# A change to a kernel

A Trainium2 kernel in raw Bass. Each change is traced through the code before it is run; then its result is given, and at the end why.

## The inputs

The reference program's inputs, by name, type and shape:

~~~text
L0_attn_x: float32 [8, 1024, 256]
L0_attn_A: float32 [256, 16, 16]
L0_attn_Bm: float32 [256, 16]
L0_attn_Cm: float32 [256, 16]
L0_attn_Dm: float32 [256]
L0_attn_ln_w: float32 [256]
L0_attn_ln_b: float32 [256]
L0_attn_W_out: float32 [256, 256]
L0_attn_b_out: float32 [256]
L0_ffn_router_weight: float32 [8, 256]
L0_ffn_correction_bias: float32 [8]
L0_ffn_w_gate: float32 [8, 256, 128]
L0_ffn_w_up: float32 [8, 256, 128]
L0_ffn_w_down: float32 [8, 128, 256]
L0_ffn_sw_gate: float32 [256, 128]
L0_ffn_sw_up: float32 [256, 128]
L0_ffn_sw_down: float32 [128, 256]
L1_attn_w_qkv: float32 [768, 256]
L1_attn_w_o: float32 [256, 256]
L1_ffn_wg: float32 [256, 8]
L1_ffn_w1: float32 [8, 256, 1024]
L1_ffn_b1: float32 [8, 1024]
L1_ffn_w2: float32 [8, 1024, 256]
L1_ffn_b2: float32 [8, 256]
~~~

## The kernel

This version passes the check below. Parts that the changes do not touch are left out, as marked.

~~~python
import concourse.bass as bass
from concourse import mybir
from contextlib import ExitStack
class Steps:
    def __init__(self, eng, sem):
        self.eng, self.sem, self.n, self.trip, self.per, self.base, self.first = eng, sem, 0, None, 0, 0, 0
    def mark(self, ins):
        ins.then_inc(self.sem, 1)
        self.n += 1
    def value(self):
        return self.n if self.trip is None else self.trip * self.per + (self.n - self.first * self.per)
    def settle(self):
# ... lines 13 to 24 left out
):
# ... lines 26 to 29 left out
    P = 128
    NB, S, D = x_in.shape
    TB = S // P
    NT = NB * TB
    N = NB * S
    ST = A_in.shape[1]
    CG = P // ST
    NG = D // CG
# ... lines 38 to 42 left out
    ROW = D + 2
    Q0 = 2 * NT + E
# ... lines 45 to 48 left out
    TR = 4
# ... lines 50 to 53 left out
    w2_v = w2_in.rearrange("e (k p) d -> e p k d", p=P)
    kpad = nc.dram_tensor("conv_kernels", [D, 2 * P], f32).ap()
    disp = nc.dram_tensor("dispatched", [TRASH + 2 * N, ROW], f32).ap()
    yexp = nc.dram_tensor("expert_rows", [2 * N + Q0 * P, D], f32).ap()
    y_h = yexp[0:2 * N, :].rearrange("(h t p k) d -> h p t k d", p=P, t=4, k=2)
    disp1 = disp[0:E * CAP, :].rearrange("(n t p) c -> n p t c", p=P, t=4)
    NBLK = E * CT // 4
    ctx = ExitStack()
    with ctx:
        def sb(name, shape, dt=f32, c=ctx):
            return c.enter_context(nc.sbuf_tensor(name, shape, dt))
        def pb(name, shape, dt=f32, c=ctx):
            return c.enter_context(nc.psum_tensor(name, shape, dt))
        sems = {}
        def sem(name):
            if name not in sems:
                sems[name] = ctx.enter_context(nc.semaphore(name))
            return sems[name]
        ident = sb("ident", [P, P])
        flip = sb("flip", [P, P])
        tri = sb("tri", [P, P], bf16)
        ones_b = sb("ones_b", [P, P], bf16)
        mask8 = sb("mask8", [P, CG])
        warm = sb("warm", [P, 1])
        half_neg = sb("half_neg", [P, TB])
        zeros = sb("zeros", [P, 2 * ROW])
        part = sb("part", [P, 1])
        w8 = sb("w8", [P, E])
        iota8 = sb("iota8", [P, E])
        cb = sb("cb", [P, E])
        rw = sb("rw", [P, DK, E])
        cols = sb("cols", [P, 16])
        gates = sb("gates", [P, NT, 2])
        slot_u = sb("slot_u", [P, NT, 2], u32)
        tile_e = sb("tile_e", [1, Q0], i32)
        ef = sb("ef", [P, Q0])
        vq = sb("vq", [P, Q0])
        tq = sb("tq", [P, Q0])
        mv = sb("mv", [P, 2, TB, 2])
        bst = sb("bst", [P, 2, TB, 6])
        vare = sb("vare", [P, 2, TB])
        rstd = sb("rstd", [P, 2, TB])
        cB = ExitStack()
        ub = sb("ub", [P, NG, 2 * P], f32, cB)
        vb = sb("vb", [P, NG, 2 * P], f32, cB)
        a_in = vb[:, :, 0:ST]
        pt = ub[:, :, P:2 * P]
        gt = ub[:, :, 0:NT]
        gm = ub[:, :, NT:2 * NT].rearrange("p (r c) t -> p r t c", c=CG)
        kev = vb[0:CG, :, 0:P]
        cB.close()
        yb = sb("yb", [P, NT, D])
        rdiff = sb("rdiff", [P, NT])
        valid1 = sb("valid1", [P, NT, 2])
        gates1 = sb("gates1", [P, NT, 2])
        vq1 = sb("vq1", [P, E * CT])
        tq1 = sb("tq1", [P, E * CT])
        idx = sb("idx", [P, 4])
        eidx = sb("eidx", [P, 2, 4, 1], u32)
        idf = sb("idf", [P, 2, 4])
        idxu = sb("idxu", [P, 4, 1], u32)
        cX = ExitStack()
        xn = sb("xn", [P, NT, ROW], f32, cX)
        sgu = sb("sgu", [P, DK, 2 * I], f32, cX)
        sdn = sb("sdn", [P, D], f32, cX)
        bo = sb("bo", [P, D], f32, cX)
        cW = ExitStack()
        xl = sb("xl", [P, 2, TB, D], f32, cW)
        cW.close()
        cW = ExitStack()
        q8 = sb("q8", [P, Q0, E], f32, cW)
        cW.close()
        cW = ExitStack()
        wgu = sb("wgu", [P, E * DK, 2 * I], f32, cW)
        cW.close()
        cE1 = ExitStack()
        yl = sb("yl", [P, 2, 4, 2, D], f32, cE1)
        cS = ExitStack()
        vv = sb("vv", [P, NG, P + 1], f32, cS)
        bcg = sb("bcg", [2 * NG, P], f32, cS)
        bc = sb("bc", [P, 2 * NG], f32, cS)
        bbd = sb("bbd", [P, NG, CG], f32, cS)
        dcg = sb("dcg", [CG, NG], f32, cS)
        cR = ExitStack()
        nst = sb("nst", [P, 2, TB, D], f32, cR)
        xt = sb("xt", [P, 2, 2, DK, P], f32, cR)
        cR.close()
        hs = sb("hs", [P, NG, NB, TB], f32, cS)
        cQ = ExitStack()
        rt = [sb(f"rt{i}", [P, NT, E], f32, cQ) for i in range(7)]
        mb = sb("mb", [P, NT, E], bf16, cQ)
        r1 = [sb(f"r1_{i}", [P, NT, 2], f32, cQ) for i in range(6)]
        iq = sb("iq", [P, Q0], f32, cQ)
        iq128 = sb("iq128", [P, Q0], f32, cQ)
        trq = sb("trq", [P, Q0], f32, cQ)
        nvq = sb("nvq", [P, Q0], f32, cQ)
        i64 = sb("i64", [P, NT], f32, cQ)
        se = [sb(f"se{i}", [P, E], f32, cQ) for i in range(6)]
        cQ.close()
        th = sb("th", [P, TR, CG, P], f32, cS)
        vst = sb("vst", [P, 2, P], f32, cS)
        hb = sb("hb", [P, 2, CG, NT], f32, cS)
# ... lines 156 to 195 left out
        oh1s = sb("oh1s", [P, NT, E], f32, cE)
        key1s = sb("key1s", [P, NT], f32, cE)
        pos1s = sb("pos1s", [P, NT], f32, cE)
        carry = sb("carry", [P, 2, E], f32, cE)
        one64 = sb("one64", [P, E * TB], f32, cE)
        slot1 = sb("slot1", [P, NT, 2], u32, cE)
        f64 = [sb(f"f64_{i}", [P, NT], f32, cE) for i in range(3)]
        g64 = z4[:, :, :].rearrange("p a d -> p (a d)")[:, 0:NT * E].rearrange("p (t e) -> p t e", e=E)
# ... lines 204 to 228 left out
        bank = [pb(f"bank{i}", [P, 512]) for i in range(8)]
# ... lines 230 to 238 left out
        def before(n):
            lv, g, gr = chunks[n]
            own = [i for i, g0, gr0 in level(lv - 1) if g0 < g + gr] if lv else []
# ... lines 242 to 254 left out
        def _(sp):
            sp.dma_start(bcg[0:NG, :], Bm_in.rearrange("(g l) n -> g (l n)", l=CG)).then_inc(sem("state_in"), 16)
            sp.dma_start(bcg[NG:2 * NG, :], Cm_in.rearrange("(g l) n -> g (l n)", l=CG)).then_inc(sem("state_in"), 16)
            sp.dma_start(cb[:, :], cb_in.partition_broadcast(P)).then_inc(sem("cb_in"), 16)
            with nc.allow_non_contiguous_dma(reason="small"):
# ... lines 260 to 263 left out
                with sp.Fori(0, NB // 2) as t:
# ... lines 265 to 267 left out
                sp.dma_start(dcg[:, :], Dm_in.rearrange("(g l) -> l g", l=CG)).then_inc(sem("dcg_in"), 16)
# ... lines 269 to 273 left out
                with sp.Fori(0, Q0 // 2) as j:
# ... lines 275 to 278 left out
                sp.dma_start(kpad[:, 0:P].rearrange("(g l) j -> l g j", l=CG), kev[:, :, :]).then_inc(sem("kpad_in"), 16)
# ... lines 280 to 283 left out
                toep = bass.AP(kpad.tensor, 0, [[CG * 2 * P, NG], [1, P], [2 * P, CG], [1, P]])
                for r in range(TR):
                    sp.dma_start(th[:, r, :, :], toep[r]).then_inc(sem(f"th_in{r}"), 16)
                with sp.Fori(1, NG // TR) as t:
                    for r in range(TR):
                        sp.wait_ge(sem("y_ps"), t * TR + (r - TR + 1))
                        sp.dma_start(th[:, r, :, :], toep[ds(t * TR + r, 1)].rearrange("o s l i -> s (o l) i")).then_inc(sem(f"th_in{r}"), 16)
# ... lines 291 to 298 left out
                with sp.Fori(1, Q0 // 8) as t:
# ... lines 300 to 312 left out
                with sp.Fori(1, NB) as t:
# ... lines 314 to 325 left out
                with sp.Fori(1, NBLK // 2) as n:
                    for r in range(2):
                        rows(n * 2 + r, r, False)
                sp.wait_ge(sem("f_stored"), 1)
                def out_load(t, r):
                    sp.dma_start(ol[:, r, :, :, :], y_h[ds(t * 2 + r, 1)].rearrange("o p t k d -> p (o t) k d")).then_inc(sem(f"ol_in{r}"), 16)
                for r in range(2):
                    out_load(0, r)
                with sp.Fori(1, NB) as t:
                    for r in range(2):
                        sp.wait_ge(sem("oo"), t * 2 + (r - 1))
                        out_load(t, r)
        @block.gpsimd
        def _(pool):
            for j, (ap, v) in enumerate(((ident, 0.0), (flip, 0.0), (tri, 1.0), (ones_b, 1.0), (mask8, 1.0), (half_neg, -0.5), (zeros, 0.0))):
                last = nc.gpsimd.memset(ap[:, :], v)
                if ap is zeros:
                    last.then_inc(sem("zeros"), 1)
                else:
                    last.then_inc(sem("consts0"), 1)
            pool.wait_ge(sem("consts0"), 6)
            nc.gpsimd.affine_select(out=ident[:, :], in_=ident[:, :], compare_op=ALU.not_equal, fill=1.0, base=0,
                                    pattern=[[-1, P]], channel_multiplier=1).then_inc(sem("consts"), 1)
            nc.gpsimd.affine_select(out=flip[:, :], in_=flip[:, :], compare_op=ALU.not_equal, fill=1.0, base=1 - P,
                                    pattern=[[1, P]], channel_multiplier=1).then_inc(sem("consts"), 1)
            nc.gpsimd.affine_select(out=tri[:, :], in_=tri[:, :], compare_op=ALU.is_gt, fill=0.0, base=0,
                                    pattern=[[1, P]], channel_multiplier=-1).then_inc(sem("consts"), 1)
            nc.gpsimd.affine_select(out=mask8[:, :], in_=mask8[:, :], compare_op=ALU.is_ge, fill=0.0, base=0,
                                    pattern=[[-ST, CG]], channel_multiplier=1).then_inc(sem("consts"), 1)
            pool.wait_ge(sem("consts"), 4)
            nc.gpsimd.affine_select(out=mask8[:, :], in_=mask8[:, :], compare_op=ALU.is_gt, fill=0.0, base=ST,
                                    pattern=[[ST, CG]], channel_multiplier=-1).then_inc(sem("consts"), 1)
            io = dict(allow_small_or_imprecise_dtypes=True)
            nc.gpsimd.iota(part[:, :], [[0, 1]], base=0, channel_multiplier=1, **io).then_inc(sem("consts"), 1)
            nc.gpsimd.iota(iota8[:, :], [[1, E]], base=0, channel_multiplier=0, **io).then_inc(sem("consts"), 1)
            nc.gpsimd.iota(w8[:, :], [[-1, E]], base=E, channel_multiplier=0, **io).then_inc(sem("consts"), 1)
            nc.gpsimd.iota(xn[:, :, D:D + 1], [[2 * P, NT], [0, 1]], base=0, channel_multiplier=2, **io).then_inc(sem("consts"), 1)
            for b in range(NB):
                pool.wait_ge(sem("ln0_var"), b + 1)
                nc.gpsimd.tensor_tensor(rstd[:, b % 2, :], vare[:, b % 2, :], half_neg[:, :], ALU.pow).then_inc(sem("ln0_rstd"), 1)
            pool.wait_ge(sem("logits0"), 1)
            pool.wait_ge(sem("xn_done"), NB)
            nc.gpsimd.iota(iq[:, :], [[1, Q0]], base=0, channel_multiplier=0, **io).then_inc(sem("iotas"), 1)
# ... lines 369 to 375 stand in the diff
            for i in range(NT):
                for k in range(2):
                    nc.gpsimd.indirect_dma_start(disp, bass.IndirectOffsetOnAxis(ap=slot_u[:, i, k:k + 1], axis=0),
                                                 xn[:, i, :], None).then_inc(sem("dispatched0"), 16)
            pool.wait_ge(sem("dispatched0"), 16 * 2 * NT)
            pool.sem_inc(sem("scattered0"), 1)
            with pool.Fori(0, Q0 // 8) as t:
                for r in range(2):
                    pool.wait_ge(sem("e_idxu"), t * 2 + (r + 1))
                    for a in range(4):
                        pool.wait_ge(sem("ey"), t * 8 + (4 * r + a + 1))
                        pool.sem_inc(sem("pool_passed"), 1)
                        nc.gpsimd.indirect_dma_start(yexp, bass.IndirectOffsetOnAxis(ap=eidx[:, r, a, :], axis=0), ey[:, r, a, :], None).then_inc(sem(f"e_out{r}"), 16)
            for r in range(2):
                pool.wait_ge(sem(f"e_out{r}"), 64 * (Q0 // 8))
            pool.sem_inc(sem("e_stored"), 1)
            nc.gpsimd.memset(one64[:, :], 1.0).then_inc(sem("consts1"), 1)
            nc.gpsimd.memset(carry[:, :, :], 0.0).then_inc(sem("consts1"), 1)
            nc.gpsimd.iota(f64[2][:, :], [[P, NT]], base=TRASH, channel_multiplier=1, **io).then_inc(sem("consts1"), 1)
            nc.gpsimd.iota(t128[:, :, :], [[0, E], [P, CT]], base=0, channel_multiplier=1, **io).then_inc(sem("consts1"), 1)
            nc.gpsimd.iota(tq1[:, :], [[P, E * CT]], base=2 * N, channel_multiplier=1, **io).then_inc(sem("consts1"), 1)
            nc.gpsimd.iota(ef[:, 0:E * CT], [[1, E], [0, CT]], base=0, channel_multiplier=0, **io).then_inc(sem("consts1"), 1)
            def pows(k, n):
                pool.wait_ge(sem(("z_var", "x1_var")[k]), n + 1)
                nc.gpsimd.tensor_tensor(erstd[:, k, :], evar[:, k, :], half_neg[:, 0:4], ALU.pow).then_inc(sem(("z_rstd", "x1_rstd")[k]), 1)
            def put1(b, half):
                pool.wait_ge(sem("slot1"), b + 1)
                for i in range(b * TB + half * 4, b * TB + half * 4 + 4):
                    nc.gpsimd.indirect_dma_start(disp, bass.IndirectOffsetOnAxis(ap=slot1[:, i, 0:1], axis=0),
                                                 xn[:, i, :], None).then_inc(sem("dispatched1"), 16)
            pows(0, 0)
            for n in range(2 * NB):
                pool.wait_ge(sem("xg_in"), 16 * (n + 1))
                nc.gpsimd.tensor_tensor(xg[:, :, :], xg[:, :, :], xn[:, 4 * n:4 * n + 4, 0:D], ALU.add).then_inc(sem("xg_sum"), 1)
                if n >= 5:
                    put1((n - 5) // 2, (n - 5) % 2)
                if n + 1 < 2 * NB:
                    pows(0, n + 1)
                pows(1, n)
            for n in range(2 * NB - 1, 2 * NB + 4):
                put1((n - 4) // 2, n % 2)
            pool.wait_ge(sem("slot1_second"), 1)
            for i in range(NT):
                nc.gpsimd.indirect_dma_start(disp, bass.IndirectOffsetOnAxis(ap=slot1[:, i, 1:2], axis=0),
                                             xn[:, i, :], None).then_inc(sem("dispatched1"), 16)
            pool.wait_ge(sem("dispatched1"), 16 * 2 * NT)
# ... lines 422 to 461 left out
            with pool.Fori(0, E // 2 - 1) as t:
# ... lines 463 to 468 left out
        @block.scalar
        def _(act):
            with nc.allow_non_contiguous_dma(reason="rows of a state matrix"):
                act.dma_start(a_in, A_in.rearrange("(g l) n m -> (l n) g m", l=CG)).then_inc(sem("state_in"), 16)
            act.wait_ge(sem("consts"), 9)
            for c in range(NG // 4):
                act.wait_ge(sem("at_ps"), c + 1)
                nc.scalar.activation(vb[:, 4 * c:4 * c + 4, P:], bank[3 + c % 2][:, :].rearrange("p (g m) -> p g m", g=4), ACT.Copy).then_inc(sem("at_bd"), 1)
            act.wait_ge(sem("v0"), 1)
            nc.scalar.activation(vb[:, :, P - 1:P], bank[7][:, 2 * NG:3 * NG].unsqueeze(2), ACT.Copy).then_inc(sem("v_first"), 1)
            def ln_part(b, h):
                if h == TB // 2:
                    act.wait_ge(sem("ln0_rows"), b + 1)
                    nc.scalar.activation(xn[:, b * TB:(b + 1) * TB, 0:D], nst[:, b % 2, :, :], ACT.Copy).then_inc(sem("xn_done"), 1)
                else:
                    n = b * TB // 2 + h
                    act.wait_ge(sem("tp_ready"), n + 1)
                    if n >= 2:
                        act.wait_ge(sem("xt_used"), n - 1)
                    nc.scalar.activation(xt[:, h % 2, :, :, :], view(h % 2, "p (a c m) -> p a c m", a=2, c=DK), ACT.Copy).then_inc(sem("xt_ready"), 1)
            def store_chunk(n):
                lv, g, gr = chunks[n]
                m = 1 << lv
                if n == level(LV - 1)[0][0]:
                    act.wait_ge(sem("v_done"), n)
                    nc.scalar.activation(vv[:, :, m:P], vb[:, :, m:P], ACT.Copy).then_inc(sem("v_half"), 1)
                    nc.scalar.activation(vv[:, :, P:P + 1], bc[:, NG:2 * NG].unsqueeze(2), ACT.Copy).then_inc(sem("v_half"), 1)
                to = vb if lv < LV - 1 else vv
                ps = bank[4 + 2 * (n % 2)][:, 0:gr * (m + P)].rearrange("p (g w) -> p g w", g=gr)
                act.wait_ge(sem("v_ps"), n + 1)
                nc.scalar.activation(to[:, g:g + gr, P - 2 * m:P - m], ps[:, :, 0:m], ACT.Copy)
                nc.scalar.activation(vb[:, g:g + gr, P:], ps[:, :, m:], ACT.Copy).then_inc(sem("v_done"), 1)
            for what, i, h in plan:
                if what == "chunk":
                    store_chunk(i)
                else:
                    ln_part(i, h)
                if (what, i, h) == ("ln", NB - 1, LNP - 1):
                    act.wait_ge(sem("logits0"), 1)
                    act.wait_ge(sem("xn_done"), NB)
                    nc.scalar.activation(rt[0][:, :, :], view(2, "p (a c) -> p a c", c=E), ACT.Sigmoid).then_inc(sem("sig0"), 1)
            for c in range(NG // 4):
                act.wait_ge(sem("k_ps"), c + 1)
                nc.scalar.activation(kev[:, 4 * c:4 * c + 4, :], bank[3 + c % 2][0:CG, :].rearrange("p (g j) -> p g j", g=4), ACT.Copy).then_inc(sem("k_out"), 1)
# ... lines 513 to 521 stand in the diff
                    act.wait_ge(sem("y_ps"), g - 1)
                    act.sem_inc(sem("act_passed"), 1)
                nc.scalar.activation(vst[:, r:r + 1, :], vv[:, ds(g, 1), 0:P], ACT.Copy).then_inc(sem("vst"), 1)
            def store_y(g, r):
                act.wait_ge(sem("y_ps"), g + 1)
                act.sem_inc(sem("act_passed"), 1)
# ... lines 528 to 534 stand in the diff
            for r in range(2):
                store_y(NG - 2 + r, r)
            nc.scalar.activation(warm[:, :], part[:, :], ACT.Silu).then_inc(sem("warm"), 1)
            def expert0(q, r, parts=(0, 1, 2)):
                if 0 in parts:
                    act.wait_ge(sem("eT_ps"), q + 1)
                    if not isinstance(q, int) or q >= 2:
                        act.wait_ge(sem("eg_ps"), q - 1)
                    nc.scalar.activation(eT[:, r, :, :], bank[r][:, 0:DK * P].rearrange("p (k m) -> p k m", k=DK), ACT.Copy).then_inc(sem("eT"), 1)
                if 1 in parts and (not isinstance(q, int) or q >= 1):
                    act.wait_ge(sem("eg_ps"), q)
                    if not isinstance(q, int) or q >= 3:
                        act.wait_ge(sem("eh"), q - 2)
                    nc.scalar.activation(esg[:, 1 - r, :], bank[3 - r][:, 0:I], ACT.Silu).then_inc(sem("esg"), 1)
                if 2 in parts and (not isinstance(q, int) or q >= 2):
                    act.wait_ge(sem("ehT_ps"), q - 1)
                    if not isinstance(q, int) or q >= 4:
                        act.wait_ge(sem("ey_ps"), q - 3)
                    nc.scalar.activation(ehT[:, r, :], bank[4 + r][:, 0:P], ACT.Copy).then_inc(sem("ehT"), 1)
            for q in range(8):
                expert0(q, q % 2)
            with act.Fori(1, Q0 // 8) as t:
                for a in range(8):
                    expert0(t * 8 + a, a % 2)
            expert0(Q0, Q0 % 2, (1, 2))
            expert0(Q0 + 1, (Q0 + 1) % 2, (2,))
            def end_copy(n):
                if not isinstance(n, int) or n >= 1:
                    act.wait_ge(sem("xT_ps"), n)
                    act.wait_ge(sem("xs4"), n)
                act.sem_inc(sem("act_passed"), 1)
                nc.scalar.activation(xs4[:, :, :], xn[:, ds(n * 4, 4), 0:D], ACT.Copy).then_inc(sem("xs4"), 1)
            def end_xT(n):
                act.wait_ge(sem("xT_ps"), n + 1)
                if not isinstance(n, int) or n >= 1:
                    act.wait_ge(sem("gu4_ps"), n)
                for k in range(DK):
                    nc.scalar.activation(xT4[:, k, :], bank[k][:, :], ACT.Copy).then_inc(sem("xT4"), 1)
            def end_gelu(n):
                act.wait_ge(sem("zT_ps"), n + 1)
                if not isinstance(n, int) or n >= 1:
                    act.wait_ge(sem("o_ps"), n)
                for k in range(DK):
                    nc.scalar.activation(gT4[:, k, :], bank[k][:, :], ACT.Gelu, bias=cols[:, 2 + k:3 + k],
# ... lines 579 to 584 left out
            def end_rows(n):
                act.wait_ge(sem("n4"), n + 1)
                act.sem_inc(sem("act_passed"), 1)
                nc.scalar.activation(xn[:, ds(n * 4, 4), 0:D], n4[:, :, :], ACT.Copy).then_inc(sem("xn1"), 1)
            def end_nT(n, b, r):
                for j in range(2):
# ... lines 591 to 595 left out
                    for k in range(DK):
                        nc.scalar.activation(nT[:, j, k, :], bank[6][:, k * 2 * P:(k + 1) * 2 * P], ACT.Copy,
# ... lines 598 to 618 left out
            with act.Fori(1, NB - 1) as b:
# ... lines 620 to 627 left out
            def high(n):
                act.wait_ge(sem("fT_ps"), n + 1)
                act.wait_ge(sem("h_ps"), n * HK)
                for k in range(DK):
                    nc.scalar.activation(fTh[:, k, :], bank[k][:, :], ACT.Copy).then_inc(sem("fTh"), 1)
# ... lines 633 to 639 left out
            for k in range(DK):
                nc.scalar.activation(fTh[:, k, :], bank[k][:, :], ACT.Copy).then_inc(sem("fTh"), 1)
# ... lines 642 to 647 left out
            with act.Fori(0, E - 1) as e:
# ... lines 649 to 658 left out
            with act.Fori(0, NB) as t:
# ... lines 660 to 664 left out
        def _(pe):
# ... lines 666 to 668 left out
            def turn(b, h):
# ... lines 670 to 674 left out
                for a in range(2):
                    for c in range(DK):
                        last = nc.tensor.transpose(bank[h % 2][:, (a * DK + c) * P:(a * DK + c + 1) * P],
                                                   nst[:, b % 2, 2 * h + a, c * P:(c + 1) * P], ident[:, :])
# ... lines 679 to 695 left out
            def double(n):
                lv, g0, gr = chunks[n]
# ... lines 698 to 702 left out
                for side, mat, cols_, done in ((0, vb, ub, "u_ps"), (1, ub, vb, "v_ps")):
                    wm = m if side == 0 and lv == LV - 1 else w
                    for i in range(gr):
                        last = nc.tensor.matmul(bank[3 + 2 * (n % 2) + side][:, i * w:i * w + wm], mat[:, g0 + i, P:],
                                                cols_[:, g0 + i, P - m:P - m + wm], start=True, stop=True)
                    last.then_inc(sem(done), 1)
            pe.wait_ge(sem("state_in"), 48)
            nc.tensor.transpose(bank[7][:, 0:2 * NG], bcg[:, :], ident[0:2 * NG, 0:2 * NG]).then_inc(sem("bc_ps"), 1)
            pe.wait_ge(sem("a_bd"), 1)
            for c in range(NG // 4):
                if c >= 2:
                    pe.wait_ge(sem("at_bd"), c - 1)
                for g in range(4):
                    last = nc.tensor.transpose(bank[3 + c % 2][:, g * P:(g + 1) * P], ub[:, 4 * c + g, P:], ident[:, :])
                last.then_inc(sem("at_ps"), 1)
            pe.wait_ge(sem("bc"), 1)
            for g in range(NG):
                last = nc.tensor.matmul(bank[7][:, 2 * NG + g:2 * NG + g + 1], ub[:, g, P:], bc[:, NG + g:NG + g + 1], start=True, stop=True)
            last.then_inc(sem("v0"), 1)
            pe.wait_ge(sem("at_bd"), NG // 4)
            pe.wait_ge(sem("v_first"), 1)
            for what, i, h in plan:
                if what == "ln":
                    ln_part(i, h)
                    continue
                if i == RANKS_BEFORE:
                    pe.wait_ge(sem("chosen0"), 1)
                    nc.tensor.matmul(bank[0][:, :], tri[:, :], mb[:, :, :].rearrange("p a e -> p (a e)"), start=True, stop=True)
                    nc.tensor.matmul(bank[1][:, :], ones_b[:, :], mb[:, :, :].rearrange("p a e -> p (a e)"), start=True, stop=True).then_inc(sem("ranks0"), 1)
                double(i)
            for side in "uv":
                pe.wait_ge(sem(side + "_done"), len(chunks))
            pe.wait_ge(sem("v_half"), 2)
            for c in range(NG // 4):
                if c >= 2:
                    pe.wait_ge(sem("k_out"), c - 1)
                for g in range(4):
                    gg = 4 * c + g
                    last = nc.tensor.matmul(bank[3 + c % 2][0:CG, g * P:(g + 1) * P], bbd[:, gg, :], vv[:, gg, 1:P + 1], start=True, stop=True)
                last.then_inc(sem("k_ps"), 1)
            for c in range(NG // 4):
                if c >= 2:
                    pe.wait_ge(sem("pt"), c - 1)
                for g in range(4):
                    last = nc.tensor.transpose(bank[5 + c % 2][:, g * P:(g + 1) * P], ub[:, 4 * c + g, 0:P], ident[:, :])
                last.then_inc(sem("pt_ps"), 1)
# ... lines 749 to 769 stand in the diff
                    pe.wait_ge(sem("vst"), t * 2 + (r + 1))
                    pe.wait_ge(sem("hb"), t * 2 + (r + 1))
                    if not isinstance(t, int) or t:
                        pe.wait_ge(sem("y_done"), t * 2 + (r - 1))
                    nc.tensor.matmul(bank[6 + r][:, :], vst[:, r, :], hb[:, r, :, :].rearrange("p l i -> p (l i)"),
                                     start=True, stop=False, skip_group_check=True)
                    pe.wait_ge(sem(f"th_in{2 * h2 + r}"), u * 16 + 16)
                    for l in range(CG):
                        last = nc.tensor.matmul(bank[6 + r][:, l * NT:(l + 1) * NT], th[:, 2 * h2 + r, l, :],
# ... lines 779 to 787 stand in the diff
            for j in range(3):
                for kd in range(DK):
                    for ko in range(DK):
                        last = nc.tensor.transpose(bank[j][:, kd * D + ko * P:kd * D + (ko + 1) * P],
                                                   wraw[:, j, ko, kd * P:(kd + 1) * P], ident[:, :])
                last.then_inc(sem("wT_ps"), 1)
            pe.wait_ge(sem("wT"), 3)
            pe.wait_ge(sem("y_done"), NG)
            pe.wait_ge(sem("wgu_in"), 32)
            pe.wait_ge(sem("wdn_in"), 16)
            def expert_registers(name):
                regs = [pe.alloc_register(f"{name}{i}") for i in range(3 + 8)]
                def read(t, a):
                    pe.reg_load(regs[a + 3], tile_e[0:1, ds(t * 8 + a, 1)])
                def value(a):
                    return bass.RuntimeValue.of_register_unchecked(regs[a + 3], min_val=0, max_val=E - 1)
                return regs, read, value
            def turn0(q, a, w):
                r = a % 2
                if a % 4 == 0:
                    pe.wait_ge(sem(f"er_in{a // 4}"), w)
                if not isinstance(q, int) or q >= 2:
                    pe.wait_ge(sem("eT"), q - 1)
                for k in range(DK):
                    last = nc.tensor.transpose(bank[r][:, k * P:(k + 1) * P], er[:, a // 4, a % 4, k * P:(k + 1) * P], ident[:, :])
                last.then_inc(sem("eT_ps"), 1)
            def up0(q, r, e):
                pe.wait_ge(sem("eT"), q + 1)
                if not isinstance(q, int) or q >= 2:
                    pe.wait_ge(sem("eh"), q - 1)
                for k in range(DK):
                    w = wgu[:, :, :].rearrange("p (e k) i -> p e (k i)", k=DK)[:, ds(e, 1), k * 2 * I:(k + 1) * 2 * I]
                    last = nc.tensor.matmul(bank[2 + r][:, 0:2 * I], eT[:, r, k, :], w.rearrange("p o i -> p (o i)"),
                                            start=(k == 0), stop=(k == DK - 1))
                last.then_inc(sem("eg_ps"), 1)
            def back0(q, r):
                pe.wait_ge(sem("eh"), q + 1)
                if not isinstance(q, int) or q >= 2:
                    pe.wait_ge(sem("ehT"), q - 1)
                nc.tensor.transpose(bank[4 + r][:, 0:P], eh[:, r, :], ident[:, :]).then_inc(sem("ehT_ps"), 1)
            def down0(q, r, e):
                pe.wait_ge(sem("ehT"), q + 1)
                if not isinstance(q, int) or q >= 2:
                    pe.wait_ge(sem("ey"), q - 1)
# ... lines 832 to 852 left out
            with pe.Fori(1, Q0 // 8) as t:
# ... lines 854 to 865 left out
            def end_turn(n, src, turned, ready, free, freed, done):
# ... lines 867 to 869 left out
                for k in range(DK):
                    for a in range(4):
                        o, rows_ = bank[k][:, a * P:(a + 1) * P], src[:, a, k * P:(k + 1) * P]
                        if turned is ident:
                            last = nc.tensor.transpose(o, rows_, ident[:, :])
# ... lines 875 to 897 left out
            def end_router(n, b, r):
                for j in range(2):
# ... lines 900 to 902 left out
                    for k in range(DK):
                        for a in range(2):
                            last = nc.tensor.transpose(bank[6][:, (2 * k + a) * P:(2 * k + a + 1) * P], n4[:, 2 * j + a, k * P:(k + 1) * P], ident[:, :])
# ... lines 906 to 920 left out
            def end_step(b, r, last=False):
                n = b * 2 + r
                if not last:
                    end_turn(n + 1, xs4, ident, "xs4", "gT4", n * 2 + 2, "xT_ps")
# ... lines 925 to 936 left out
            end_turn(0, xs4, ident, "xs4", None, 0, "xT_ps")
# ... lines 938 to 941 left out
            with pe.Fori(1, NB - 1) as b:
# ... lines 943 to 961 left out
            def turn2(n, r, w):
                pe.wait_ge(sem(f"fr_in{r}"), w)
                pe.wait_ge(sem("fTl"), n * 2 + 2)
                for k in range(DK):
                    for a in range(4):
                        last = nc.tensor.transpose(bank[k][:, a * P:(a + 1) * P], fr[:, r, a, k * P:(k + 1) * P], ident[:, :])
# ... lines 968 to 980 left out
            def down2(e, n, r, par):
                pe.wait_ge(sem("w_split"), e * 4 + 4)
                pe.wait_ge(sem("fy_free"), n + 1)
                for j in range(HK):
                    pe.wait_ge(sem("h_lo"), n * HK + (j + 3))
                    for a in range(4):
                        o = bank[4 + 2 * par + a // 2][:, (a % 2) * D:(a % 2 + 1) * D]
                        hh, hl = hTh[:, j, a * P:(a + 1) * P], hTl[:, j, a * P:(a + 1) * P]
                        for i, (x, y) in enumerate(((hh, w2h), (hh, w2l), (hl, w2h))):
                            last = nc.tensor.matmul(o, x, y[:, r, j, :], start=(j == 0 and i == 0 and a % 2 == 0),
                                                    stop=(j == HK - 1 and i == 2), skip_group_check=True)
# ... lines 992 to 1000 left out
            with pe.Fori(0, E // 2 - 1) as t:
# ... lines 1002 to 1008 left out
        def _(dve):
# ... lines 1010 to 1016 left out
            full = [P, NG, CG, ST]
            w.run(v.tensor_tensor(ub[:, :, P:].rearrange("p g (l m) -> p g l m", l=CG), a_in.unsqueeze(2).broadcast_to(full),
# ... lines 1019 to 1022 left out
            w.mark(v.tensor_copy(ub[:, :, P - 1], bc[:, 0:NG]))
            fb = [P, NG, CG]
# ... lines 1025 to 1049 left out
            def store_chunk(n):
# ... lines 1051 to 1054 left out
                last = v.tensor_copy(ub[:, g:g + gr, P - 2 * m:P - m], ps[:, :, 0:m])
                if lv < LV - 1:
                    dve.wait_ge(sem("v_ps"), n + 1)
                    last = v.tensor_copy(ub[:, g:g + gr, P:], ps[:, :, m:])
# ... lines 1059 to 1063 left out
            def bce(ap):
                return ap.unsqueeze(1).broadcast_to([P, NT, E])
            def bct(ap):
                return ap.unsqueeze(2).broadcast_to([P, NT, E])
# ... lines 1068 to 1079 left out
            def routing():
# ... lines 1081 to 1104 left out
                c.run(v.tensor_tensor(t3[:, :, :].rearrange("p t (g k) -> p (t g) k", g=2), sc[:, :, :].rearrange("p t (g k) -> p (t g) k", g=2),
                                      e_[:, :, :].rearrange(fl).unsqueeze(2).broadcast_to([P, 2 * NT, G2]), ALU.mult))
# ... lines 1107 to 1113 left out
                c.run(v.tensor_scalar(xn[:, :, D + 1], key, -1.0, float(E), ALU.mult, ALU.add))
# ... lines 1115 to 1147 left out
                c.run(v.tensor_copy(cnt[:, :], flat(run).rearrange(et, e=E)[:, :, NT - 1]))
# ... lines 1149 to 1152 left out
                c.run(v.tensor_tensor(flat(tot).rearrange(et, e=E), cnt[:, :].unsqueeze(2).broadcast_to([P, E, NT]),
                                      i64[:, :].unsqueeze(1).broadcast_to([P, E, NT]), ALU.is_gt))
# ... lines 1155 to 1192 left out
                c.run(v.tensor_reduce(nvq[:, :], q8[:, :, :], AX.X, ALU.add))
                yield
                c.run(v.tensor_tensor(nvq[:, :], nvq[:, :], iq128[:, :], ALU.subtract))
                yield
                c.run(v.tensor_scalar(vq[:, :], nvq[:, :], part[:, 0:1], None, ALU.is_gt))
                yield
                c.run(v.tensor_tensor(tq[:, :], vq[:, :], trq[:, :], ALU.mult))
                yield
                c.run(v.tensor_tensor(tq[:, :], trq[:, :], tq[:, :], ALU.subtract))
                yield
                dve.sem_inc(sem("routed0"), 1)
            ln_stats(0)
            ln_rows(0)
            ln_stats(1)
            steps = routing()
            for what, i, h in plan:
                if what == "ln":
                    continue
                lv, c_ = chunks[i][0], i - level(chunks[i][0])[0][0]
                if i == RANKS_BEFORE:
                    while not chosen:
                        next(steps)
                store_chunk(i)
                if 2 * lv < NB:
                    if c_ == 2:
                        ln_rows(2 * lv + 1)
                    if 2 * lv + 2 < NB:
                        if c_ == 4:
                            ln_stats(2 * lv + 2)
                        if c_ == 8:
                            ln_rows(2 * lv + 2)
                        if c_ == 9:
                            ln_stats(2 * lv + 3)
                else:
                    for _ in range(2):
                        next(steps, None)
            for _ in steps:
                pass
            dve.wait_ge(sem("k_out"), NG // 4)
            dve.wait_ge(sem("dcg_in"), 16)
            v.tensor_tensor(kev[:, :, P - 1], kev[:, :, P - 1], dcg[:, :], ALU.add).then_inc(sem("kernels"), 1)
            for g in range(NG + 1):
                if g < NG:
# ... lines 1236 to 1247 stand in the diff
                        dve.wait_ge(sem("y_ps"), t * 2 + (r - 1))
                    sh = [P, CG, NT]
# ... lines 1250 to 1256 stand in the diff
                v.tensor_copy(w[:, :, :].rearrange("p k d -> p (k d)"), bank[j][:, :]).then_inc(sem("wT"), 1)
            z = st
            def numbers(u, r, t):
                z.run(v.tensor_tensor(idx[:, :], er[:, r, :, D + 1], ef[:, ds(u * 4, 4)], ALU.is_equal))
                z.run(v.tensor_tensor(idx[:, :], idx[:, :], er[:, r, :, D], ALU.add))
                dve.sem_inc(sem("e_idx"), 1)
                z.run(v.tensor_tensor(idx[:, :], idx[:, :], vq[:, ds(u * 4, 4)], ALU.mult))
                z.run(v.tensor_tensor(eidx[:, r, :, 0], idx[:, :], tq[:, ds(u * 4, 4)], ALU.add))
                dve.sem_inc(sem("e_idxu"), 1)
            def expert0(q, a, t, parts=(0, 1)):
                loop = not isinstance(q, int)
                r = a % 2
                if 0 in parts:
                    dve.wait_ge(sem("esg"), q + 1)
                    if loop or q >= 2:
                        dve.wait_ge(sem("ehT_ps"), q - 1)
                    v.tensor_tensor(eh[:, r, :], bank[2 + r][:, I:2 * I], esg[:, r, :], ALU.mult).then_inc(sem("eh"), 1)
                if 1 in parts and (loop or q >= 2):
                    b = (a - 2) % 8
                    half, u = b // 4, (t - 1 if a < 2 else t) * 2 + b // 4
                    if b % 4 == 0:
                        dve.wait_ge(sem(f"er_in{half}"), t * 16 + 16)
                        if loop:
                            dve.wait_ge(sem(f"e_out{half}"), t * 64)
                        numbers(u, half, t)
                    dve.wait_ge(sem("ey_ps"), q - 1)
                    v.tensor_copy(ey[:, half, b % 4, :], bank[6 + r][:, 0:D]).then_inc(sem("ey"), 1)
            for q in range(8):
                expert0(q, q, 0)
            with dve.Fori(1, Q0 // 8) as t:
                z.enter(t, 8, 1)
                for a in range(8):
                    expert0(t * 8 + a, a, t)
            z.leave(Q0 // 8 - 1)
            for a in range(2):
                expert0(Q0 + a, a, Q0 // 8, (1,))
            y = st
            def row(n, a):
                return yb[:, ds(n * 4 + a, 1), :].rearrange("p o d -> p (o d)")
            def stats(k, n):
                for a in range(4):
                    y.mark(v.bn_stats(est[:, a, :], row(n, a)))
                y.settle()
# ... lines 1300 to 1364 left out
            def end_slots(b):
# ... lines 1366 to 1387 left out
                y.run(v.tensor_scalar(xn[:, ds(b * TB, TB), D + 1], key1s[:, ds(b * TB, TB)], -1.0, float(E), ALU.mult, ALU.add))
# ... lines 1389 to 1426 left out
            with dve.Fori(2, NB - 1) as b:
# ... lines 1428 to 1436 left out
            y.run(v.tensor_tensor(g64, oh1s[:, :, :], carry[:, 0, :].unsqueeze(1).broadcast_to([P, NT, E]), ALU.mult))
# ... lines 1438 to 1504 left out
            with dve.Fori(0, E // 2 - 1) as t:
# ... lines 1506 to 1531 left out
            with dve.Fori(1, NB) as t:
# ... lines 1533 to 1558 left out
~~~

## The check

Each version is built for the chip and then run in the instruction-level simulator with its race detector on. The run must end, and the outputs must be finite and agree with the reference within bounds. A version can fail by a data race, a semaphore race, a deadlock, NaN or inf, wrong values, a read of memory that it has not written, or a refusal by the build. The simulator fills memory that was never written with NaN and refuses most reads of bytes that still belong to an earlier tile. The race detector takes semaphore waits and drains, with what follows from them, as order. Queue order serves between TensorE's matmuls and transposes, except in the row-tile case below; on another engine it does not order a compute instruction's write after an earlier compute instruction's read, whatever the distance. It also counts as data races, when nothing orders them, two engines on one PSUM bank and 32-partition quadrant, reads included; two matmuls from different row tiles of one tiling mode into one bank and quadrant; and two Pool instructions in which different Q7 cores both read or both write the same 16 partitions, the cores being counted from each operand's start partition. A wait on an engine's compute instruction covers its earlier compute instructions. Most reads of SBUF or PSUM bytes last written under another tensor's name are refused, padding included.

## Change 1, to the kernel above

~~~diff
--- before.py
+++ after.py
@@ -369,7 +369,9 @@
             nc.gpsimd.iota(iq128[:, :], [[P, Q0]], base=0, channel_multiplier=0, **io).then_inc(sem("iotas"), 1)
             nc.gpsimd.iota(trq[:, :], [[P, Q0]], base=2 * N, channel_multiplier=1, **io).then_inc(sem("iotas"), 1)
             nc.gpsimd.iota(i64[:, :], [[P, NT]], base=0, channel_multiplier=0, **io).then_inc(sem("iotas"), 1)
-            nc.gpsimd.memset(hs[:, :, :, 0], 0.0).then_inc(sem("states"), 1)
+            nc.gpsimd.memset(hs[:, :, :, 0], 0.0).then_inc(sem("states0"), 1)
+            pool.wait_ge(sem("states0"), 1)
+            pool.sem_inc(sem("states1"), 1)
             pool.wait_ge(sem("routed0"), 1)
             pool.wait_ge(sem("xn_done"), NB)
             pool.wait_ge(sem("filled0"), 16 * (Q0 // 2))
@@ -513,9 +515,12 @@
             for c in range(NG // 4):
                 act.wait_ge(sem("pt_ps"), c + 1)
                 nc.scalar.activation(pt[:, 4 * c:4 * c + 4, :], bank[5 + c % 2][:, :].rearrange("p (g j) -> p g j", g=4), ACT.Copy).then_inc(sem("pt"), 1)
+            def store_state(half, c):
+                act.wait_ge(sem(f"step_ps{half}"), c + 1)
+                nc.scalar.activation(hs[:, half * NG // 2:(half + 1) * NG // 2, :, c + 1],
+                                     bank[(5, 2)[half]][:, 0:NG // 2 * NB].rearrange("p (g b) -> p g b", b=NB), ACT.Copy).then_inc(sem(f"states{half}"), 1)
             for c in range(TB - 1):
-                act.wait_ge(sem("step_ps"), c + 1)
-                nc.scalar.activation(hs[:, :, :, c + 1], bank[5][:, 0:NG * NB].rearrange("p (g b) -> p g b", g=NG), ACT.Copy).then_inc(sem("states"), 1)
+                store_state(0, c)
             act.wait_ge(sem("routed0"), 2)
             def copy_v(g, r):
                 if not isinstance(g, int) or g >= 2:
@@ -528,7 +533,12 @@
                 nc.scalar.activation(yb[:, :, ds(g * CG, CG)], view(6 + r, "p (l i) -> p i l", l=CG), ACT.Copy).then_inc(sem("y_done"), 1)
             for r in range(2):
                 copy_v(r, r)
-            with act.Fori(0, NG // 2 - 1) as t:
+            for t in range(TB - 1):
+                for r in range(2):
+                    copy_v(t * 2 + (r + 2), r)
+                    store_y(t * 2 + r, r)
+                store_state(1, t)
+            with act.Fori(TB - 1, NG // 2 - 1) as t:
                 for r in range(2):
                     copy_v(t * 2 + (r + 2), r)
                     store_y(t * 2 + r, r)
@@ -749,21 +759,25 @@
             pe.wait_ge(sem("pt"), NG // 4)
             pe.wait_ge(sem("k_out"), NG // 4)
             pe.wait_ge(sem("xn_done"), NB)
+            def step(half, c):
+                b, g0 = bank[(5, 2)[half]], half * NG // 2
+                pe.wait_ge(sem("gt"), g0 + NG // 2)
+                pe.wait_ge(sem(f"states{half}"), c + 1)
+                nc.tensor.matmul(b[:, 0:NG // 2 * NB].rearrange("p (g b) -> p g b", b=NB), ident[:, :],
+                                 gt[:, g0:g0 + NG // 2, :].rearrange("p g (b t) -> p g b t", b=NB)[:, :, :, c],
+                                 start=True, stop=False, skip_group_check=True)
+                for g in range(NG // 2):
+                    last = nc.tensor.matmul(b[:, g * NB:(g + 1) * NB], vb[:, g0 + g, P:], hs[:, g0 + g, :, c],
+                                            start=False, stop=(g == NG // 2 - 1), skip_group_check=True)
+                last.then_inc(sem(f"step_ps{half}"), 1)
             for g in range(NG):
                 if g >= 4:
                     pe.wait_ge(sem("g_used"), g - 3)
-                nc.tensor.matmul(bank[3 + g % 4][:, :].rearrange("p (t c) -> p t c", c=CG), pt[:, g, :], xn[:, :, g * CG:(g + 1) * CG],
+                nc.tensor.matmul(bank[(3, 4, 6, 7)[g % 4]][:, :].rearrange("p (t c) -> p t c", c=CG), pt[:, g, :], xn[:, :, g * CG:(g + 1) * CG],
                                  start=True, stop=True).then_inc(sem("g_ps"), 1)
+                if g > NG // 2 and g % 2 and (g - NG // 2) // 2 < TB - 1:
+                    step(0, (g - NG // 2) // 2)
             pe.wait_ge(sem("g_used"), NG)
-            pe.wait_ge(sem("gt"), NG)
-            for c in range(TB - 1):
-                pe.wait_ge(sem("states"), c + 1)
-                nc.tensor.matmul(bank[5][:, 0:NG * NB].rearrange("p (g b) -> p g b", g=NG), ident[:, :],
-                                 gt.rearrange("p g (b t) -> p g b t", b=NB)[:, :, :, c], start=True, stop=False, skip_group_check=True)
-                for g in range(NG):
-                    last = nc.tensor.matmul(bank[5][:, g * NB:(g + 1) * NB], vb[:, g, P:], hs[:, g, :, c],
-                                            start=False, stop=(g == NG - 1), skip_group_check=True)
-                last.then_inc(sem("step_ps"), 1)
             def out_pair(u, h2):
                 t = u * 2 + h2
                 for r in range(2):
@@ -779,9 +793,12 @@
                                                 xn[:, :, ds(t * 2 * CG + (r * CG + l), 1)].rearrange("p i o -> p (i o)"),
                                                 start=False, stop=(l == CG - 1), skip_group_check=True)
                     last.then_inc(sem("y_ps"), 1)
-            for h2 in range(2):
-                out_pair(0, h2)
-            with pe.Fori(1, NG // TR) as u:
+            for u in range(NG // TR // 2):
+                for h2 in range(2):
+                    out_pair(u, h2)
+                    if 2 * u + h2 < TB - 1:
+                        step(1, 2 * u + h2)
+            with pe.Fori(NG // TR // 2, NG // TR) as u:
                 for h2 in range(2):
                     out_pair(u, h2)
             pe.wait_ge(sem("wraw_in"), 48)
@@ -1236,12 +1253,12 @@
                     dve.wait_ge(sem("g_ps"), g + 1)
                     if g >= 2:
                         dve.wait_ge(sem("gt"), g - 1)
-                    v.tensor_tensor(gm[:, g % 2, :, :], bank[3 + g % 4][:, :].rearrange("p (t c) -> p t c", c=CG),
+                    v.tensor_tensor(gm[:, g % 2, :, :], bank[(3, 4, 6, 7)[g % 4]][:, :].rearrange("p (t c) -> p t c", c=CG),
                                     mask8[:, :].unsqueeze(1).broadcast_to([P, NT, CG]), ALU.mult).then_inc(sem("g_used"), 1)
                 if g >= 1:
                     dve.wait_ge(sem("g_used"), g)
                     v.tensor_reduce(gt[:, g - 1, :], gm[:, (g - 1) % 2, :, :], AX.X, ALU.add).then_inc(sem("gt"), 1)
-            dve.wait_ge(sem("states"), TB)
+            dve.wait_ge(sem("states0"), TB)
             def spread(t):
                 for r in range(2):
                     if not isinstance(t, int):
@@ -1250,7 +1267,10 @@
                     v.tensor_tensor(hb[:, r, :, :], hs[:, ds(t * 2 + r, 1), :, :].rearrange("p o b t -> p o (b t)").broadcast_to(sh),
                                     mask8[:, :].unsqueeze(2).broadcast_to(sh), ALU.mult).then_inc(sem("hb"), 1)
             spread(0)
-            with dve.Fori(1, NG // 2) as t:
+            with dve.Fori(1, NG // 4) as t:
+                spread(t)
+            dve.wait_ge(sem("states1"), TB)
+            with dve.Fori(NG // 4, NG // 2) as t:
                 spread(t)
             for j, w in enumerate((woT, wvT, waT)):
                 dve.wait_ge(sem("wT_ps"), j + 1)
~~~

### Trace

1. The diff, hunk by hunk.
   - Pool: the `hs[:, :, :, 0]` memset now increments `states0`, then Pool waits for it and adds 1 to `states1`.
   - ACT: `store_state(half, c)` copies bank 5 or bank 2 into half of `hs`. Half 0 runs where the old loop stood.
   - ACT: the first TB-1 trips of the y loop are unrolled, each ending in `store_state(1, t)`.
   - PE: `step(half, c)` covers NG/2 groups. The g matmuls move from banks 3-6 to 3, 4, 6, 7, with `step(0, ..)` between them, and the old step loop is removed.
   - PE: `out_pair` is unrolled for the first half with `step(1, ..)` after each pair but the last.
   - DVE: the bank list follows, the wait becomes `states0`, and the spread loop is split by a `states1` wait.

2. Sizes. The bank views (`a=2, c=DK` in 512 columns) give DK = 2 and D = 256. `put1` handles 4 tiles per half, so TB = 8. `mask8` and `i64` fit CG = 8 and NT = 64, hence NB = 8 and NG = 32. CG*NT = 512 fills one bank, which agrees with `bank[6 + r][:, l * NT:(l + 1) * NT]`.

3. `states0` and `states1`. Can another increment meet Pool's wait for 1? ACT increments `states0` only after `step_ps0`, and that step itself waits for `states0` to reach 1. The memset is therefore the only first increment. `pool.sem_inc` follows a wait for completion, so column 0 of `hs` has landed. Each semaphore ends at 1 + 7 = 8 = TB, which is what DVE waits for. Closed.

4. Half 0 in the g loop. Steps come at g = 17, 19, ..., 29, giving c = 0..6; g = 31 gives 7 and is skipped. `step(0, 0)` needs `gt` at 16. DVE reaches that in its iteration 16, after `g_ps` 17, and PE has already issued g = 17. Each later step waits for `states0` at c+1, so ACT has read bank 5 before it is rewritten. No cycle.

5. Banks. Bank 5 last held the `pt` transposes, and `pt` at NG//4 is waited for. Bank 7 held v0, closed by `v_first`; `g_used` at NG covers banks 6 and 7 before `out_pair`. Bank 2 held the logits read by the Sigmoid on ACT, and PE waits for `k_out`, a later ACT instruction. After the steps, the wT transposes write bank 2 again. The last ACT read of it, `store_state(1, 6)`, precedes later copies whose `vst` counts PE waits for. Closed on the printed lines. Operand shapes are 16 x 8 = 128 columns, legal in one bank.

6. Deadlock in the interleave. After `out_pair(0)`, PE runs `step(1, 0)`. ACT in trip 0 does `copy_v(2)` (y_ps 1), `store_y(0)`, `copy_v(3)` (y_ps 2), `store_y(1)`, then waits for `step_ps1` 1. `out_pair(1)` needs vst 3 and 4 and y_done 1 and 2, all before that wait. A middle trip, t = 3: `out_pair(3)` needs vst 7 and 8, from ACT trip 2. In the last, t = 6, ACT issues vst 16 before `store_state(1, 6)`, and `out_pair(7)` needs only 15 and 16. DVE's `hb` 17 follows `states1` 8. No cycle.

7. `hs` during the overlap. DVE's first loop reads groups 0..15 for t = 0..7, while ACT writes groups 16..31. Disjoint; the second loop is behind `states1` at TB. Closed.

8. What does moving half 1 past the first `out_pair` expose? `step(1, c)` reads `gt[:, 16:32]` with `gt = ub[:, :, 0:NT]`, and `vb[:, g0 + g, P:]`. Both `ub` and `vb` belong to `cB`, and `cB.close()` stands directly before `yb = sb("yb", [P, NT, D])`. Sizes per partition: `ub` is 32*256*4 = 32768 bytes, `vb` the same, and `yb` 64*256*4 = 65536 bytes. So `yb` takes exactly the released bytes: tile i < 32 of `yb` lies on row i of `ub`, and tiles 32..63 on the rows of `vb`.

9. What `store_y(g)` writes: `yb[:, :, ds(g * CG, CG)]`, which is columns 8g..8g+7 of every row of `ub` and `vb`. Does this reach `vb[.., P:]` before the steps end? By ACT trip 6 the largest g is 13, columns 104..111, below 128. `store_y(14)` and later follow `store_state(1, 6)` on ACT, which waited for the last step. The `vb` operand is therefore safe.

10. Does it reach `gt`? For c the step reads columns b*8 + c, b = 0..7, of `ub` rows 16..31. `store_y(0)` writes columns 0..7 of those rows, so column 0, read by `step(1, 0)`, is among its bytes.

11. Order between those two. `store_y(0)` waits for `y_ps` at 1, which PE gives in the middle of `out_pair(0)`, and ACT's preceding `copy_v(2)` also needs only 1. `step(1, 0)` waits for `gt` at 32 and `states1` at 1, which come from DVE and Pool. The second half of `out_pair(0)` waits for vst 2 and hb 2; `y_done` is not waited for at t = 0. Neither side waits for the other. The Trainium skill's overview states that engines run in parallel and synchronize only through semaphores. ACT's write and PE's read of the same SBUF bytes are unordered. The removed loop had finished every `gt` read before the first `y_ps`.

12. Later trips. `step(1, 1)` waits for `states1` 2, which ACT gives after `store_y(0)` and `store_y(1)`. Its b = 0 and b = 1 columns (1 and 9) then hold y values under the name `yb`. That is an ordered read of another tensor's bytes, and its values would be wrong too. It comes after step 11 in program order.

13. Weighing. Counts, banks and the interleave hold. The fault is `yb` lying over `gt`. The first conflict is `store_y(0)` against the identity matmul of `step(1, 0)`, unordered whatever the timing; the read of `yb` bytes as `ub` follows by the kernel's order at `step(1, 1)`, and may already occur at `step(1, 0)` if ACT finishes early. The forecast is a data race first, with the refused read as the close alternative.

Verdict before the run: it fails with a data race (chance of passing: 4 in 100).

### Result

The version read memory that it had not written, or went out of bounds.

~~~text
RuntimeError: Attempt to read data for sbuf tensor ub (id: 30) accessed memory that's potentially conflicting with
  - yb (line 64, 
~~~

## Trying a fix

Steps 8 to 12 found this fault: the message's `ub` is the operand `gt` of `step(1, c)`, and `yb` (its entry is cut) lies over it. `gt` needs bytes untouched through `store_y(13)`; columns `P` to `P + NT - 1` qualify, because matmul g has finished with `pt[:, g, :]`.

~~~diff
--- before.py
+++ after.py
@@ -99,5 +99,5 @@
         a_in = vb[:, :, 0:ST]
         pt = ub[:, :, P:2 * P]
-        gt = ub[:, :, 0:NT]
+        gt = ub[:, :, P:P + NT]
         gm = ub[:, :, NT:2 * NT].rearrange("p (r c) t -> p r t c", c=CG)
         kev = vb[0:CG, :, 0:P]
~~~

`gt` now takes columns 128 to 191, while `store_y(0)` to `store_y(13)` write only columns 0 to 111, and later stores follow the last step. Each reduce overwrites row g of `pt` only after `g_ps` and `g_used` cover its reader. `gm` keeps columns 64 to 127, and no space is added. The remaining risks are a left-out user of these columns or a second fault in the interleave; both look small. Chance of passing: 84 in 100.

The patched version passed the check.

The run confirms that with `gt` at columns 128 to 191 the version meets the check, with the interleaved steps kept; it was not run on a chip. The patch cures the fault: it moves the operand off the bytes that the early stores write, adds no wait and gives up no overlap. The forecast's risk of a left-out user of these columns did not materialize in the check.

## Why change 1 failed

The rule is the check's: most reads of bytes last written under another tensor's name are refused. Before the change, the removed loop finished every read of `gt` before the first `out_pair`, and `store_y(0)` waits for that pair's `y_ps`. That order alone let `gt` lie in columns which `yb` reuses.

A chip would be harmed (not run): by the code's own order, `step(1, 1)` adds finite y values into the states.

The trace in hindsight. Steps 8 to 12 reached the cause. Step 13 went wrong: "The forecast is a data race first, with the refused read as the close alternative."

It assumed that the unordered pair would be reported before the refusal. Nothing printed says so. If `store_y(0)` lands before the identity matmul of `step(1, 0)`, that very read is already refused. If it lands later, both sides of step 11's unordered pair have run before `step(1, 1)`, by the printed order: `pe.wait_ge(sem(f"states{half}"), c + 1)` follows two `store_y` calls on ACT. Step 12's "It comes after step 11 in program order" holds for `step(1, 1)`, but program order does not fix which report comes first at `step(1, 0)`.

The race of step 11 stands by the printed waits, but no run shows it reported. The patched version does not have it, since `gt` and the columns of `store_y(0)` are disjoint there.

To carry over. When a reader is moved later past writes to a tensor that reuses its released bytes, compare the columns of each write with those still to be read, trip by trip. Where a semaphore puts the foreign write before the read, and nothing writes the bytes again under the reader's name in between, expect the check, which refuses most such reads, to refuse it on every schedule that reaches it; if an earlier trip is a race, that may be reported first.
